# Row sums of the pruned right-hand columns in the prune phase: discard buffer and ordering of the ScalarE accumulation passes

A Trainium2 kernel in raw Bass, reviewed for correctness before it was run.

## The reference

~~~python
import numpy as np
import jax
import jax.numpy as jnp
def _softmax(x, axis=-1):
    return jax.nn.softmax(x, axis=axis)
def _gelu(x):
    return jax.nn.gelu(x, approximate=True)
def _silu(x):
    return jax.nn.silu(x)
def _sigmoid(x):
    return jax.nn.sigmoid(x)
def _layernorm(x, axis=-1, eps=1e-05):
    m = jnp.mean(x, axis=axis, keepdims=True)
    v = jnp.var(x, axis=axis, keepdims=True)
    return (x - m) / jnp.sqrt(v + eps)
def _scatter_add(tgt, idx, src, axis=0):
    return tgt.at[idx].add(src)
def _segment_sum(src, seg, n):
    return jax.ops.segment_sum(src, seg, n)
kernel_name = 'mk_adj_resnorm_d4_adj_r2_c8e243'
def setup_inputs(seed: int=0):
    np.random.seed(seed)
    _w = jnp.asarray
    def _rec_inputs():
        import jax
        import jax.numpy as jnp
        _gk = jax.random.key(seed)
        x = -0.000929 + 1 * jax.random.normal(jax.random.fold_in(_gk, 1), (4096, 64), jnp.float32)
        _a = jax.random.bernoulli(jax.random.fold_in(_gk, 2), 0.000976562, (4096, 4096))
        _a = jnp.logical_or(_a, jnp.swapaxes(_a, -1, -2))
        _a = jnp.logical_or(_a, jnp.eye(4096, dtype=bool))
        _af = _a.astype(jnp.float32)
        _af = _af * jax.random.uniform(jax.random.fold_in(_gk, 3), (4096, 4096), jnp.float32, 0.05, 1)
        adj = _af
        return (x, adj)
    x, adj = _rec_inputs()
    def _L0_gnn_setup():
        import jax, jax.numpy as jnp
        import numpy as np
        N = 8192
        F_IN = 64
        F_OUT = 64
        key = jax.random.key(seed)
        k1, k2, k3 = jax.random.split(key, 3)
        inp = jax.random.normal(k1, (N, F_IN), dtype=jnp.float32)
        adj = jax.random.uniform(k2, (N, N), dtype=jnp.float32)
        limit = np.sqrt(6.0 / (F_IN + F_OUT)).astype(np.float32)
        W = jax.random.uniform(k3, (F_IN, F_OUT), dtype=jnp.float32, minval=-limit, maxval=limit)
        b = jnp.zeros((F_OUT,), dtype=jnp.float32)
        return {'input': inp, 'adj': adj, 'W': W, 'b': b}
    _L0_gnn_all = _L0_gnn_setup()
    _L0_gnn_in = {k: v for k, v in _L0_gnn_all.items() if k in ('W', 'b')}
    del _L0_gnn_all
    def _L1_gnn_setup():
        import jax, jax.numpy as jnp
        import numpy as np
        N = 8192
        D_IN = 64
        D_OUT = 64
        EDGE_P = 0.002
        key = jax.random.key(seed)
        kx, ka, kw = jax.random.split(key, 3)
        X = jax.random.normal(kx, (N, D_IN), dtype=jnp.float32)
        adj = (jax.random.uniform(ka, (N, N)) < EDGE_P).astype(jnp.float32)
        W = jax.random.normal(kw, (D_OUT, 2 * D_IN), dtype=jnp.float32) * (1.0 / np.sqrt(2 * D_IN))
        return {'X': X, 'adj': adj, 'W': W}
    _L1_gnn_all = _L1_gnn_setup()
    _L1_gnn_in = {k: v for k, v in _L1_gnn_all.items() if k in ('W',)}
    del _L1_gnn_all
    def _L2_gnn_setup():
        import jax, jax.numpy as jnp
        import numpy as np
        N = 2048
        D = 64
        NUM_LAYERS = 2
        THETA0 = 0.000244
        THETA_MAX = 0.0003
        LAM = 0.1
        TAU = 1.0
        EPS = 1e-06
        H_DENSITY = 0.005
        def _safe_norm(x, axis):
            return jnp.sqrt(jnp.maximum(jnp.sum(x * x, axis=axis), 1e-16))
        def _layer(x, H, W, Theta, Wq, bq, Wv, bv, iteration):
            scale = D ** (-0.5)
            theta_base = THETA0 + (1.0 - np.exp(-LAM * iteration)) * (THETA_MAX - THETA0)
            th_comp = theta_base
            th_edge = min(theta_base, 0.8)
            th_node = min(theta_base, 0.7)
            structural = _safe_norm(x @ W, axis=1)
            Q = x @ Wq + bq
            V = x @ Wv + bv
            edge_feat = H.T @ V
            att = Q @ edge_feat.T * scale * H
            att = jax.nn.softmax(att, axis=1)
            att_scores = att.mean(axis=0)
            importance = 0.5 * structural + 0.5 * att_scores
            comp_scores = jax.nn.softmax(importance / TAU)
            comp_mask = comp_scores >= th_comp
            x_comp = x * comp_mask[:, None]
            nrm = jnp.maximum(_safe_norm(x_comp, axis=1), 1e-08)
            xn = x_comp / nrm[:, None]
            cos = xn @ xn.T
            edge_scores = jax.nn.softmax(cos * H / TAU, axis=1)
            edge_mask = (edge_scores >= th_edge) & comp_mask[:, None]
            H_pruned = H * edge_mask
            connectivity = H_pruned.sum(axis=1)
            feat_mag = _safe_norm(x_comp, axis=1)
            node_scores = jax.nn.softmax(connectivity * feat_mag / TAU)
            connected = (H_pruned * edge_mask).sum(axis=1) > 0
            node_mask = (node_scores >= th_node) & connected
            x_final = x_comp * node_mask[:, None]
            vdeg = jnp.maximum(H_pruned.sum(axis=1), EPS)
            edeg = jnp.maximum(H_pruned.sum(axis=0), EPS)
            dv_isqrt = 1.0 / jnp.sqrt(vdeg)
            de_inv = 1.0 / edeg
            transformed = x_final @ W
            agg = H_pruned.T * dv_isqrt[None, :] @ transformed
            agg = agg * de_inv[:, None]
            msg = dv_isqrt[:, None] * (H_pruned @ agg)
            msg = msg @ Theta
            return jax.nn.relu(msg)
        key = jax.random.key(seed)
        ks = jax.random.split(key, 8)
        xav = 0.125
        X = jax.random.normal(ks[0], (N, D), jnp.float32) * 0.05
        W = jax.random.normal(ks[1], (D, D), jnp.float32) * xav
        Theta = jax.random.normal(ks[2], (D, D), jnp.float32) * xav
        Wq = jax.random.normal(ks[3], (D, D), jnp.float32) * xav
        bq = jnp.zeros((D,), jnp.float32)
        Wv = jax.random.normal(ks[4], (D, D), jnp.float32) * xav
        bv = jnp.zeros((D,), jnp.float32)
        H = (jax.random.uniform(ks[7], (N, N)) < H_DENSITY).astype(jnp.float32)
        return {'X': X, 'W': W, 'Theta': Theta, 'Wq': Wq, 'bq': bq, 'Wv': Wv, 'bv': bv, 'H': H}
    _L2_gnn_all = _L2_gnn_setup()
    _L2_gnn_in = {k: v for k, v in _L2_gnn_all.items() if k in ('W', 'Theta', 'Wq', 'bq', 'Wv', 'bv')}
    del _L2_gnn_all
    def _L3_gnn_setup():
        import jax, jax.numpy as jnp
        import numpy as np
        N, D_IN, D_OUT = (4096, 64, 64)
        MAX_NEIGH = 100
        DECAY = 0.5
        key = jax.random.key(seed)
        k1, k2, k3, k4 = jax.random.split(key, 4)
        stdv = 1.0 / np.sqrt(D_OUT)
        inputs = {'input': jax.random.normal(k1, (N, D_IN), dtype=jnp.float32), 'adj': jax.random.randint(k2, (N, N), 0, 2).astype(jnp.float32), 'weight': jax.random.uniform(k3, (D_IN, D_OUT), minval=-stdv, maxval=stdv, dtype=jnp.float32), 'bias': jax.random.uniform(k4, (D_OUT,), minval=-stdv, maxval=stdv, dtype=jnp.float32)}
        return inputs
    _L3_gnn_all = _L3_gnn_setup()
    _L3_gnn_in = {k: v for k, v in _L3_gnn_all.items() if k in ('weight', 'bias')}
    del _L3_gnn_all
    return {'x': x, 'adj': adj, 'L0_gnn_W': _L0_gnn_in['W'], 'L0_gnn_b': _L0_gnn_in['b'], 'L1_gnn_W': _L1_gnn_in['W'], 'L2_gnn_W': _L2_gnn_in['W'], 'L2_gnn_Theta': _L2_gnn_in['Theta'], 'L2_gnn_Wq': _L2_gnn_in['Wq'], 'L2_gnn_bq': _L2_gnn_in['bq'], 'L2_gnn_Wv': _L2_gnn_in['Wv'], 'L2_gnn_bv': _L2_gnn_in['bv'], 'L3_gnn_weight': _L3_gnn_in['weight'], 'L3_gnn_bias': _L3_gnn_in['bias']}
def reference(x, adj, L0_gnn_W, L0_gnn_b, L1_gnn_W, L2_gnn_W, L2_gnn_Theta, L2_gnn_Wq, L2_gnn_bq, L2_gnn_Wv, L2_gnn_bv, L3_gnn_weight, L3_gnn_bias):
    import jax
    import jax.numpy as jnp
    def _L0_gnn_ref(input, adj, W, b):
        import jax, jax.numpy as jnp
        import numpy as np
        N = 8192
        F_IN = 64
        F_OUT = 64
        h = input @ W
        out = adj @ h + b
        return out
    def _L1_gnn_ref(X, adj, W):
        import jax, jax.numpy as jnp
        import numpy as np
        N = 8192
        D_IN = 64
        D_OUT = 64
        EDGE_P = 0.002
        deg = jnp.sum(adj, axis=1, keepdims=True)
        nb_agg = adj @ X / jnp.maximum(deg, 1.0)
        X_cat = jnp.concatenate([X, nb_agg], axis=1)
        out = X_cat @ W.T
        return jax.nn.relu(out)
    def _L2_gnn_ref(X, W, Theta, Wq, bq, Wv, bv, H):
        import jax, jax.numpy as jnp
        import numpy as np
        N = 2048
        D = 64
        NUM_LAYERS = 2
        THETA0 = 0.000244
        THETA_MAX = 0.0003
        LAM = 0.1
        TAU = 1.0
        EPS = 1e-06
        H_DENSITY = 0.005
        def _safe_norm(x, axis):
            return jnp.sqrt(jnp.maximum(jnp.sum(x * x, axis=axis), 1e-16))
        def _layer(x, H, W, Theta, Wq, bq, Wv, bv, iteration):
            scale = D ** (-0.5)
            theta_base = THETA0 + (1.0 - np.exp(-LAM * iteration)) * (THETA_MAX - THETA0)
            th_comp = theta_base
            th_edge = min(theta_base, 0.8)
            th_node = min(theta_base, 0.7)
            structural = _safe_norm(x @ W, axis=1)
            Q = x @ Wq + bq
            V = x @ Wv + bv
            edge_feat = H.T @ V
            att = Q @ edge_feat.T * scale * H
            att = jax.nn.softmax(att, axis=1)
            att_scores = att.mean(axis=0)
            importance = 0.5 * structural + 0.5 * att_scores
            comp_scores = jax.nn.softmax(importance / TAU)
            comp_mask = comp_scores >= th_comp
            x_comp = x * comp_mask[:, None]
            nrm = jnp.maximum(_safe_norm(x_comp, axis=1), 1e-08)
            xn = x_comp / nrm[:, None]
            cos = xn @ xn.T
            edge_scores = jax.nn.softmax(cos * H / TAU, axis=1)
            edge_mask = (edge_scores >= th_edge) & comp_mask[:, None]
            H_pruned = H * edge_mask
            connectivity = H_pruned.sum(axis=1)
            feat_mag = _safe_norm(x_comp, axis=1)
            node_scores = jax.nn.softmax(connectivity * feat_mag / TAU)
            connected = (H_pruned * edge_mask).sum(axis=1) > 0
            node_mask = (node_scores >= th_node) & connected
            x_final = x_comp * node_mask[:, None]
            vdeg = jnp.maximum(H_pruned.sum(axis=1), EPS)
            edeg = jnp.maximum(H_pruned.sum(axis=0), EPS)
            dv_isqrt = 1.0 / jnp.sqrt(vdeg)
            de_inv = 1.0 / edeg
            transformed = x_final @ W
            agg = H_pruned.T * dv_isqrt[None, :] @ transformed
            agg = agg * de_inv[:, None]
            msg = dv_isqrt[:, None] * (H_pruned @ agg)
            msg = msg @ Theta
            return jax.nn.relu(msg)
        x = X
        for it in range(NUM_LAYERS):
            x = _layer(x, H, W, Theta, Wq, bq, Wv, bv, it)
        return x
    def _L3_gnn_ref(input, adj, weight, bias):
        import jax, jax.numpy as jnp
        import numpy as np
        N, D_IN, D_OUT = (4096, 64, 64)
        MAX_NEIGH = 100
        DECAY = 0.5
        support = input @ weight
        mask = (adj != 0).astype(support.dtype)
        rank = jnp.cumsum(mask, axis=1)
        deg = rank[:, -1:]
        k = jnp.minimum(deg, float(MAX_NEIGH))
        pos = rank - (deg - k)
        w = mask * jnp.where(pos > 0, DECAY ** (k - pos), 0.0)
        out = w @ support + bias
        return out
    x = _layernorm(x + _L0_gnn_ref(x, adj, L0_gnn_W, L0_gnn_b), axis=-1)
    x = _layernorm(x + _L1_gnn_ref(x, adj, L1_gnn_W), axis=-1)
    x = _layernorm(x + _L2_gnn_ref(x, L2_gnn_W, L2_gnn_Theta, L2_gnn_Wq, L2_gnn_bq, L2_gnn_Wv, L2_gnn_bv, adj), axis=-1)
    x = _layernorm(x + _L3_gnn_ref(x, adj, L3_gnn_weight, L3_gnn_bias), axis=-1)
    return x
_drawn_inputs = setup_inputs
def setup_inputs(seed=0):
    import zlib
    import numpy as np
    out = dict(_drawn_inputs(seed))
    spreads = {'L0_gnn_b': (0.0, 0.1), 'L2_gnn_bq': (0.0, 0.1), 'L2_gnn_bv': (0.0, 0.1)}
    factors = {}
    for name, (base, spread) in spreads.items():
        noise = np.random.default_rng([zlib.crc32(name.encode()), seed]).standard_normal(out[name].shape)
        drawn = base * np.exp(spread * noise) if base else spread * noise
        out[name] = jnp.asarray(drawn.astype(out[name].dtype))
    for name, factor in factors.items():
        out[name] = (out[name] * factor).astype(out[name].dtype)
    return out
~~~

## The kernel before

This version failed with a data race:

~~~text
RaceCondition: Single-core race (core 0)
WRITE(rows) without proper synchronization with prior op WRITE(rows) which is Activation instruction #180, but this WRITE is only synchronized with Activation instructions through #179.
Prior Instruction I-6563 : ACT Activation wait:S[i0_prune_right_columns_pruned]>=1 out=[dt.float32@rows_set:[[1024, 128], [1, 1024]], dt.float32@mean_set+23:[[32, 128], [1, 1]]] in=[dt.float32@stream_set+15360:[[24576, 128], [1, 1024]], 0, 1, 0] func=ActivationFunctionType.Copy  update:S[i0_prune_right_columns_summed]++1
Current Instruction I-6567 : ACT Activation wait:S[i0_prune_right_columns_pruned]>=2 out=[dt.float32@rows_set:[[1024, 128], [1, 1024]], dt.float32@mean_set+24:[[32, 128], [1, 1]]] in=[dt.float32@stream_set+19456:[[24576, 128], [1, 1024]], 0, 1, 0] func=ActivationFunctionType.Copy  update:S[i0_prune_right_columns_summed]++1
~~~

Parts that the change does not touch are left out, as marked.

~~~python
import concourse.bass as bass
from concourse import mybir
from contextlib import ExitStack, contextmanager
import numpy as np
F32 = mybir.dt.float32
BF16 = mybir.dt.bfloat16
I32 = mybir.dt.int32
ALU = mybir.AluOpType
ACT = mybir.ActivationFunctionType
AX = mybir.AxisListType
P = 128
N = 4096
F = 64
NB = N // P
HALF = N // 2
HB = NB // 2
BANK = 512
LN_EPS = 1e-5
DEG_EPS = 1e-6
NORM_FLOOR = 1e-16
FEAT_FLOOR = 1e-8
NEG_HUGE = -3.0e38
REFUSE = 1.0e30
MAX_NEIGH = 100
ONE_EXPONENT = 2 ** 23
NOT_EDGE = 2 * MAX_NEIGH
THETAS = [0.000244 + (1.0 - float(np.exp(-0.1 * it))) * (0.0003 - 0.000244) for it in range(2)]
# ... lines 28 to 45 left out
def last_step(n, seq=range(32)):
    return Step(n, n, None, 1, seq)
def wait(e, sem, value):
    if isinstance(value, int) and value <= 0:
        return
    e.wait_ge(sem, value)
def build(nc, d):
    ctx = ExitStack()
    with ctx:
        def sb(name, shape, dt=F32):
            return ctx.enter_context(nc.sbuf_tensor(name, shape, dt))
        ps = ctx.enter_context(nc.psum_tensor("ps", [P, 8, BANK], F32))
        res = sb("res", [P, NB, F])
        moved = sb("moved", [P, NB, F])
        xw = sb("xw", [P, NB, F])
        spare = sb("spare", [P, 2, NB, F])
# ... lines 62 to 65 left out
        curT = sb("curT", [P, HALF])
        rows = sb("rows", [P, 2 * BANK])
        edgeT = sb("edgeT", [P, HALF])
        q2 = sb("query_twice", [P, N])
# ... lines 70 to 102 left out
        Hp = nc.dram_tensor("pruned", (NB, P, N), F32, kind="Internal").ap()
# ... lines 104 to 107 left out
        def phase(name, ahead=()):
            made = list(ahead)
            def sem(n):
                s = nc.alloc_semaphore(f"{name}_{n}")
# ... lines 112 to 117 left out
        def loads_ahead(name):
            return [nc.alloc_semaphore(f"{name}_row_block_loaded{s}") for s in range(4)]
# ... lines 120 to 154 left out
        def rows_to_columns(bank):
            in_slots = columns(bank).rearrange("p (j a i h) -> p j i a h", j=2, a=2, h=2)
            for m in range(8):
                last = nc.tensor.matmul(in_slots[:, m // 4, m % 4], rows[:, P * m:P * m + P], ident[:, 0::32],
                                        start=True, stop=True)
            return last
# ... lines 161 to 171 left out
        QB = NB // 4
# ... lines 173 to 226 left out
        def accumulate(block, sem, matrix_b, column_sums, moved_ready, banks_free, side={}, scalar_side={},
                       seq=range(NB), slots=(0, 1, 2, 3, 4, 5), resident=0, issued=0, loaded=(), lead=8, bank=0):
            SL = len(slots)
# ... lines 230 to 234 left out
            def _(sp):
                def body(t):
                    if t.k < max(resident, issued):
                        return
                    wait(sp, used, t.n - (SL - 1))
                    if column_sums:
                        wait(sp, added, t.n - (SL - 1))
                    sp.dma_start(slot[slots[t.k % SL]], matrix_b[t.block]).then_inc(loaded[t.k % SL], 16)
                row_blocks(sp, SL, lead, body, seq)
            @block.scalar
            def _(act):
                act.wait_ge(*moved_ready)
                def body(t):
                    wait(act, used, t.n - (SL - 1))
                    nc.scalar.activation(stage[:, t.k % SL, :], natural_block(moved, t.block), ACT.Copy)\
                        .then_inc(staged, 1)
                    if t.it is None and t.k in scalar_side:
# ... lines 252 to 283 left out
            def _(dve):
                def body(t):
                    src = slot[slots[t.k % SL]]
                    if t.k >= resident:
                        dve.wait_ge(loaded[t.k % SL], 16 * (t.turn(SL, resident) + 1))
                    wait(dve, added, t.n)
                    if t.it is None and t.k == 0:
                        nc.vector.tensor_copy(spare_block, src).then_inc(added, 1)
# ... lines 292 to 294 left out
        def edge_pass(block, sem, src, src_ready, begun=()):
# ... lines 296 to 311 left out
            def _(dve):
                v = nc.vector
                do = Chain(dve, chain)
                for k in range(4):
                    dve.wait_ge(v_ready, k + 1)
                    v.tensor_tensor(part(moved, k), part(nat4, k), per_feature(bv, QB), ALU.add).then_inc(v_taken, 1)
                dve.wait_ge(xw_ready, 1)
                v.tensor_copy(xw[:, :, :], nat4).then_inc(xw_taken, 1)
# ... lines 320 to 368 left out
        def take_rows(copy, base, groups, taken):
            for g in groups:
                copy(rows[32 * g:32 * g + 1, :], ps[32 * g:32 * g + 1, base:base + 2, :].rearrange("p a b -> p (a b)"))\
                    .then_inc(taken, 1)
        with phase("l0") as (block, sem):
# ... lines 374 to 421 left out
            def _(dve):
# ... lines 423 to 425 left out
                do(v.memset(centre_w[:, :], 0.0))
                do(v.memset(rows[:, :], 0.0))
                do(v.memset(ones[:, :], 1.0))
                do(v.memset(zeros_b[:, :], 0.0))
# ... lines 430 to 441 left out
                dve.wait_ge(h_ready, 1)
                v.tensor_copy(moved[:, :, :], nat4).then_inc(h_taken, 1)
            groups = (len(loads) + 2) // 3
            accumulate(block, sem, adjT_b, in_order, (h_taken, 1), (h_taken, 1),
# ... lines 446 to 452 left out
        with phase("l1") as (block, sem):
# ... lines 454 to 467 left out
            def _(dve):
# ... lines 469 to 474 left out
                norm.variances(dve, do)
                norm.scale(dve, do, moved, nat4, x_made)
                dve.wait_ge(x_made, 4)
                v.tensor_copy(res[:, :, :], moved[:, :, :]).then_inc(res_copied, 1)
                dve.wait_ge(deg_ready, 1)
                v.tensor_scalar(st["rdeg"][:, :], columns(4), 1.0, None, ALU.max).then_inc(deg_taken, 1)
# ... lines 481 to 486 left out
            def side(pe):
                pe.wait_ge(rows_taken, 4)
                rows_to_columns(4).then_inc(deg_ready, 1)
                pe.wait_ge(deg_taken, 1)
                fold(moved, fold4b).then_inc(fold_ready, 1)
                pe.wait_ge(fold_taken, 1)
                project(nat4b, curT, w1s).then_inc(self_ready, 1)
# ... lines 494 to 544 left out
        SOFT = ("part_max", "all_max", "bias_ready", "part_sum", "all_sum")
        SL3 = 3
        CHUNK = 2 * BANK
        NC = N // CHUNK
        held = [stream[:, s, :] for s in range(3)]
        prod = [stream[:, 3 + s, :] for s in range(3)]
        def score_products(pe, t, scores_ready, chunk_used, stationary, operands):
            for c in range(NC):
                if t.n == 0:
                    pe.wait_ge(*operands[c])
                slot = (NC * t.k + c) % SL3
                wait(pe, chunk_used, t.n * NC + (c - 2))
                rows_n = slice(P * t.block, P * t.block + P)
                for h in range(2):
# ... lines 559 to 572 left out
        def weighted_scores(dve, t, block_in, seen, scores_ready, chunk_used, max_ready, between=None):
            s = t.k % SL3
            for c in range(NC):
                slot = (NC * t.k + c) % SL3
                if between and c == NC - 1:
                    between()
# ... lines 579 to 581 left out
                nc.vector.tensor_tensor_reduce(
                    out=prod[s][:, cols], in0=ps[:, 2 * slot:2 * slot + 2, :].rearrange("p a b -> p (a b)"),
                    in1=block_in[:, cols], scale=1.0, scalar=NEG_HUGE, op0=ALU.mult, op1=ALU.max,
                    accum_out=mx4[:, s, c:c + 1]).then_inc(chunk_used, 1)
# ... lines 586 to 588 left out
        def exponentials(act, t, max_ready, exp_done):
            s = t.k % SL3
            act.wait_ge(max_ready, t.n + 1)
            nc.scalar.activation(prod[s], prod[s], ACT.Exp, bias=negmax[:, s:s + 1],
                                 accum_out=zsum[:, s:s + 1]).then_inc(exp_done, 1)
        for it in range(2):
            th = THETAS[it]
            last_it = it == 1
            with phase(f"i{it}_attend") as (block, sem):
                loaded = [sem(f"block_loaded{s}") for s in range(SL3)]
                scores_ready, chunk_used, max_ready = sem("scores_ready"), sem("chunk_used"), sem("max_ready")
                seen = sem("scores_seen")
# ... lines 601 to 603 left out
                R, LEAD = 3, 8
# ... lines 605 to 613 left out
                def _(sp):
                    def body(t):
                        if t.k >= R:
                            sp.wait_ge(chunk_used, t.n * NC - (SL3 - 1) * NC)
                            sp.dma_start(held[t.k % SL3], adj_b[t.block]).then_inc(loaded[t.k % SL3], 16)
                    row_blocks(sp, 3, LEAD, body, seq)
                @block.tensor
                def _(pe):
                    def column_sum(t):
                        s = t.k % SL3
                        pe.wait_ge(rz_ready, t.n + 1)
                        add_column_sums(rz[:, s:s + 1], prod[s]).then_inc(summed, 1)
                    def body(t):
                        score_products(pe, t, scores_ready, chunk_used, q2,
                                       ((edge_low, 1), (edge_low, 2), (edge_high, 1), (edge_high, 2)))
                        if t.n == 0:
                            column_sums_begin()
                        if t.n >= 2:
                            column_sum(t.back(2))
                    for n in range(NB):
                        body(last_step(n, seq))
                    column_sum(last_step(NB - 2, seq))
                    column_sum(last_step(NB - 1, seq))
                @block.vector
                def _(dve):
                    def reciprocal(t):
                        s = t.k % SL3
                        dve.wait_ge(exp_done, t.n + 1)
                        nc.vector.reciprocal(rz[:, s:s + 1], zsum[:, s:s + 1]).then_inc(rz_ready, 1)
                    def body(t):
                        if t.k >= R:
                            dve.wait_ge(loaded[t.k % SL3], 16 * (t.turn(SL3, R) + 1))
                        wait(dve, summed, t.n - 2)
                        weighted_scores(dve, t, held[t.k % SL3], seen, scores_ready, chunk_used, max_ready,
                                        (lambda: reciprocal(t.back(1))) if t.k >= 1 else None)
                    row_blocks(dve, 3, LEAD, body, seq)
                    reciprocal(last_step(NB - 1, seq))
                @block.scalar
                def _(act):
                    row_blocks(act, 3, LEAD, lambda t: exponentials(act, t, max_ready, exp_done), seq)
            with phase(f"i{it}_prune") as (block, sem):
                rows_taken, att_ready, chain = sem("rows_taken"), sem("att_ready"), sem("dve_step")
                comp_ready, mask_ready, masked = sem("comp_ready"), sem("mask_ready"), sem("nodes_masked")
                comp_sems = {n: sem("comp_" + n) for n in SOFT}
                @block.scalar
                def _(act):
                    take_rows(nc.scalar.copy, 6, (0, 1), rows_taken)
                    global_softmax_scalar(act, comp_sems)
                @block.gpsimd
                def _(pool):
                    global_softmax_pool(pool, comp_sems)
                @block.tensor
                def _(pe):
                    pe.wait_ge(rows_taken, 4)
                    rows_to_columns(0).then_inc(att_ready, 1)
                    pe.wait_ge(comp_ready, 1)
                    for c in range(HB):
                        for h in range(2):
                            b = 2 * c + h
                            last = nc.tensor.matmul(fold4b[F * h:F * h + F, P * c:P * c + P],
                                                    comp_b[:, b:b + 1].to_broadcast([P, F]), ident_b[:, :],
                                                    start=True, stop=True)
                        if c % 4 == 3:
                            last.then_inc(mask_ready, 1)
                @block.vector
                def _(dve):
                    v = nc.vector
                    do = Chain(dve, chain)
                    take_rows(v.tensor_copy, 6, (2, 3), rows_taken)
                    do(v.tensor_scalar(st["score"][:, :], st["struct"][:, :], 0.5, None, ALU.mult))
                    dve.wait_ge(att_ready, 1)
                    do(v.tensor_scalar(st["mean"][:, :], columns(0), 0.5 / N, None, ALU.mult))
                    do(v.tensor_tensor(st["score"][:, :], st["mean"][:, :], st["score"][:, :], ALU.add))
                    global_softmax_vector(dve, do, comp_sems)
                    do(v.tensor_scalar(st["comp"][:, :], st["score"][:, :], th, None, ALU.is_ge))
                    v.tensor_copy(comp_b[:, :], st["comp"][:, :]).then_inc(comp_ready, 1)
                    do(v.tensor_scalar(st["refuse"][:, :], st["comp"][:, :], -REFUSE, REFUSE, ALU.mult, ALU.add))
                    do(v.tensor_tensor(st["feat"][:, :], st["norm"][:, :], st["comp"][:, :], ALU.mult))
                    do(v.tensor_scalar(st["feat"][:, :], st["feat"][:, :], FEAT_FLOOR, None, ALU.max))
                    for k in range(4):
                        dve.wait_ge(mask_ready, k + 1)
                        v.tensor_tensor(bank_of(edgeT, k), bank_of(fold4b, k), bank_of(accT, k), ALU.mult)\
                            .then_inc(masked, 1)
                loaded = [sem(f"block_loaded{s}") for s in range(SL3)]
                stored = [sem(f"block_stored{s}") for s in range(SL3)]
                scores_ready, chunk_used, max_ready = sem("scores_ready"), sem("chunk_used"), sem("max_ready")
                seen = sem("scores_seen")
                exp_done, cut_ready = sem("exp_done"), sem("cut_ready")
                conn_right, conn_ready = st["mean"], sem("row_sums_added")
                kept_right, right_summed = sem("right_columns_kept"), sem("right_columns_summed")
                pruned, pruned_right = sem("left_columns_pruned"), sem("right_columns_pruned")
                LEFT = 3 * CHUNK
                unused = rows
                seq = [23, 24, 25, 26, 27, 28, 29, 30, 31, *range(23)]
                R, LEAD = 3, 11
                summed, rows_ready, deg_ready, inverse_ready, copies_ready, copies_taken = (
                    sem(n) for n in ("block_summed", "edge_sums_taken", "edge_sums_ready", "edge_inverse_ready",
                                     "inverse_copied", "inverse_taken"))
                moved_ready, deg_floor, deg_root = sem("moved_ready"), sem("deg_floor"), sem("deg_root")
                node_chain = sem("node_step")
                node_sems = {n: sem("node_" + n) for n in SOFT}
                chunk_loaded = [sem(f"chunk_loaded{s}") for s in range(3)]
                gathered, turned, aggT_taken, agg_turned, agg_scaled, scattered = (
                    sem(n) for n in ("gathered", "turned", "gathered_taken", "aggregate_turned",
                                     "aggregate_scaled", "scattered"))
                msg_taken, out_ready, out_taken = sem("msg_taken"), sem("out_ready"), sem("out_taken")
                next_ahead = loads_ahead("l3" if last_it else f"i{it + 1}_edge")
                norm = LayerNorm(sem) if last_it else None
                chunk_slot = [spare_block, slot[6], slot[7]]
                groups, CH = 8, 4
                by_place = accT[:, :].rearrange("p (m q r) -> p q m r", q=4, r=32)
                turned_pair = [stream[:, 2 * y:2 * y + 2, :].rearrange("p s n -> p (s n)") for y in range(3)]
                def first_row(c):
                    return (24 + 8 * c) % NB
                def place(n):
                    return (n + 8) % NB
                def buffer(t):
                    if t.k < R:
                        return held[(t.k + 2) % SL3]
                    return spare_block if t.k == R else held[(t.k + 1) % SL3]
                @block.sync
                def _(sp):
                    def store(t):
                        s = t.k % SL3
                        sp.wait_ge(pruned, t.n + 1)
                        sp.wait_ge(pruned_right, t.n + 1)
                        sp.dma_start(Hp[t.block], prod[s]).then_inc(stored[s], 16)
                    def load(t):
                        sp.dma_start(buffer(t), adj_b[t.block]).then_inc(loaded[t.k % SL3], 16)
                    def body(t):
                        if t.k >= SL3:
                            store(t.back(SL3))
                        if t.k in (3, 4, 5):
                            load(Step(t.n + 1, t.k + 1, None, 3, seq))
                        if t.k >= 7:
                            load(t)
                    load(Step(3, 3, None, 3, seq))
                    row_blocks(sp, 3, LEAD + 3, body, seq)
                    def load_chunk(x):
                        g, c = divmod(x, CH)
                        rows_c = slice(first_row(c), first_row(c) + 8)
                        sp.dma_start(chunk_slot[x % 3].rearrange("p (n j) -> p n j", n=8),
                                     Hp[rows_c].rearrange("n p j -> p n j")[:, :, BANK * g:BANK * g + BANK])\
                            .then_inc(chunk_loaded[x % 3], 16)
                    for s in range(SL3):
                        sp.wait_ge(stored[s], 16 * 3)
                    load_chunk(0)
                    store(last_step(NB - 3, seq))
                    for s, n in enumerate((6, 6, 5)):
                        sp.wait_ge(stored[s], 16 * n)
                    sp.wait_ge(scores_ready, NB * NC)
                    load_chunk(1)
                    store(last_step(NB - 2, seq))
                    for s, n in enumerate((9, 8, 8)):
                        sp.wait_ge(stored[s], 16 * n)
                    load_chunk(2)
                    store(last_step(NB - 1, seq))
                    for s in range(SL3):
                        sp.wait_ge(stored[s], 16 * len(range(s, NB, SL3)))
                    for x in range(3, groups * CH):
                        sp.wait_ge(gathered, x - 2)
                        sp.wait_ge(turned, x - 2)
                        load_chunk(x)
                    for done, slots_free in ((groups - 1, (2, 3)), (groups, (0, 1))):
                        sp.wait_ge(scattered, done)
                        for s in slots_free:
                            sp.dma_start(stream[:, s, :], adjT_b[NB - 1 - s] if last_it else adj_b[s]).then_inc(next_ahead[s], 16)
                @block.tensor
                def _(pe):
                    def column_sum(t):
                        pe.wait_ge(pruned, t.n + 1)
                        pe.wait_ge(pruned_right, t.n + 1)
                        add_column_sums(ones[:, :], prod[t.k % SL3]).then_inc(summed, 1)
                    def body(t):
                        score_products(pe, t, scores_ready, chunk_used, x2,
# ... lines 789 to 801 left out
                    def gather(x):
# ... lines 803 to 805 left out
                        if c == 0:
                            wait(pe, aggT_taken, g - 1)
                        if x == CH:
                            pe.wait_ge(copies_taken, 1)
                        for k in range(8):
                            h = k % 2
                            last = nc.tensor.matmul(ps[F * h:F * h + F, 4 + g % 2, :],
                                                    natural_block(moved, first_row(c) + k), src[:, k, :],
                                                    start=c == 0 and k < 2, stop=c == CH - 1 and k >= 6,
                                                    skip_group_check=True)
                        last.then_inc(gathered, 1)
                    def aggregate(g):
                        pe.wait_ge(aggT_taken, g + 1)
                        wait(pe, agg_scaled, 16 * g)
                        for b in range(16):
                            for q in range(4):
# ... lines 822 to 831 left out
                            for h in range(2):
                                src = turned_pair[(2 * g + h) % 3].rearrange("p (n b r) -> p n b r", n=16, r=32)
                                for q in range(4):
                                    r = slice(32 * q, 32 * q + 32)
                                    last = nc.tensor.matmul(ps[F * h:F * h + F, q, :], agg[g % 2][r, b, :],
                                                            src[r, :, b, :], start=g == 0 and b == 0,
                                                            stop=g == groups - 1 and b == 15, skip_group_check=True)
                        last.then_inc(scattered, 1)
                    for g in range(groups):
                        for c in range(CH):
                            gather(CH * g + c)
                            if c == 0 and g > 0:
                                scatter(g - 1)
                        if g == 0:
                            pe.wait_ge(inverse_ready, 1)
                            for q in range(4):
                                for o in range(4):
                                    last = nc.tensor.matmul(
                                        ps[32 * o:32 * o + 32, 5, P + NB * q:P + NB * q + NB],
                                        ident[:, 32 * q:32 * q + 32], st["var"][:, :], start=True, stop=True)
                            last.then_inc(copies_ready, 1)
                        aggregate(g)
                    scatter(groups - 1)
                    pe.wait_ge(msg_taken, 4)
                    for pair in ((0, 8), (24, 16)):
                        for k in range(8):
                            for n in pair:
                                h, m = divmod(place(n + k), 16)
                                last = nc.tensor.matmul(nat4b[:, n + k, :], accT[F * h:F * h + F, P * m:P * m + P],
                                                        theta[F * h:F * h + F, :], start=True, stop=True)
                        last.then_inc(out_ready, 1)
                @block.vector
                def _(dve):
                    def prune(t):
                        s = t.k % SL3
                        dve.wait_ge(exp_done, t.n + 1)
                        nc.vector.scalar_tensor_tensor(
                            out=cut[:, s:s + 1], in0=zsum[:, s:s + 1], scalar=th,
                            in1=st["refuse"][:, bass.ds(t.block, 1)], op0=ALU.mult, op1=ALU.add)\
                            .then_inc(cut_ready, 1)
                        dve.wait_ge(cut_ready, t.n + 1)
                        nc.vector.scalar_tensor_tensor(
                            out=prod[s][:, 0:LEFT], in0=prod[s][:, 0:LEFT], scalar=cut[:, s:s + 1],
                            in1=buffer(t)[:, 0:LEFT], op0=ALU.is_ge, op1=ALU.mult,
                            accum_out=st["conn"][:, bass.ds(t.block, 1)]).then_inc(pruned, 1)
                    def body(t):
                        s = t.k % SL3
                        if t.k >= R:
                            dve.wait_ge(loaded[s], 16 * (t.turn(SL3, R) + 1))
                        wait(dve, stored[s], t.turn(SL3) * 16)
                        wait(dve, summed, t.n - 2)
                        weighted_scores(dve, t, buffer(t), seen, scores_ready, chunk_used, max_ready)
                        if t.k == 0:
                            prune(t)
                        if t.k >= 2:
                            prune(t.back(1))
                    row_blocks(dve, 3, LEAD, body, seq)
                    prune(last_step(NB - 1, seq))
                    dve.wait_ge(pruned, NB)
                    dve.wait_ge(right_summed, NB)
                    v = nc.vector
                    v.tensor_tensor(st["conn"][:, :], st["conn"][:, :], conn_right[:, :], ALU.add)\
                        .then_inc(conn_ready, 1)
                    dve.wait_ge(conn_ready, 1)
                @block.gpsimd
                def _(pool):
                    def body(t):
                        s = t.k % SL3
                        right = prod[s][:, LEFT:N]
                        pool.wait_ge(cut_ready, t.n + 1)
                        nc.gpsimd.tensor_scalar(right, right, cut[:, s:s + 1], None, ALU.is_ge).then_inc(kept_right, 1)
                        pool.wait_ge(kept_right, t.n + 1)
                        nc.gpsimd.tensor_tensor(right, right, buffer(t)[:, LEFT:N], ALU.mult)\
                            .then_inc(pruned_right, 1)
                    for n in range(NB):
                        body(last_step(n, seq))
                @block.scalar
                def _(act):
                    def sum_right(t):
                        act.wait_ge(pruned_right, t.n + 1)
                        nc.scalar.activation(unused[:, :], prod[t.k % SL3][:, LEFT:N], ACT.Copy,
                                             accum_out=conn_right[:, bass.ds(t.block, 1)]).then_inc(right_summed, 1)
                    def body(t):
                        exponentials(act, t, max_ready, exp_done)
                        if t.k >= 1:
                            sum_right(t.back(1))
                    row_blocks(act, 3, LEAD, body, seq)
                    sum_right(last_step(NB - 1, seq))
                @block.scalar
                def _(act):
                    act.wait_ge(summed, NB)
                    take_rows(nc.scalar.copy, 6, (0, 1), rows_ready)
                    global_softmax_scalar(act, node_sems)
                    act.wait_ge(deg_floor, 1)
                    nc.scalar.activation(st["dv"][:, :], st["dv"][:, :], ACT.Sqrt).then_inc(deg_root, 1)
                    for g in range(groups):
                        act.wait_ge(gathered, CH * g + CH)
                        nc.scalar.copy(aggT[g % 2], ps[:, 4 + g % 2, :]).then_inc(aggT_taken, 1)
                        if g == 0:
                            act.wait_ge(copies_ready, 1)
                            nc.scalar.copy(inverse[:, :, :], ps[:, 5, P:2 * P].rearrange("p (q a) -> p a q", q=4))\
                                .then_inc(copies_taken, 1)
                            act.wait_ge(copies_taken, 1)
                        wait(act, scattered, g - 1)
                        for b in range(16):
                            if b % 8 == 0:
                                act.wait_ge(agg_turned, 2 * g + b // 8 + 1)
                            nc.scalar.activation(agg[g % 2][:, b, :], ps[:, 6 + b // 8, F * (b % 8):F * (b % 8) + F],
                                                 ACT.Copy, scale=inverse[:, slot_of_column_block(4 * g + b // 4), b % 4:b % 4 + 1])\
                                .then_inc(agg_scaled, 1)
                    act.wait_ge(scattered, groups)
                    for q in (0, 1):
                        nc.scalar.copy(by_place[:, q], ps[:, q, :].rearrange("p (m r) -> p m r", r=32))                            .then_inc(msg_taken, 1)
                    if last_it:
                        for k in range(4):
                            act.wait_ge(norm.centred, k + 1)
                            nc.scalar.activation(part(tmp, k), part(res, k), ACT.Square).then_inc(norm.squared, 1)
                @block.gpsimd
                def _(pool):
                    global_softmax_pool(pool, node_sems)
                @block.vector
                def _(dve):
                    v = nc.vector
                    do = Chain(dve, node_chain)
                    def turn(x):
                        dve.wait_ge(chunk_loaded[x % 3], 16 * (x // 3 + 1))
                        y = x // 2
                        if y >= 3:
                            dve.wait_ge(scattered, (y - 3) // 2 + 1)
                        v.transpose(turned_pair[y % 3][:, N * (x % 2):N * (x % 2) + N], chunk_slot[x % 3])\
                            .then_inc(turned, 1)
                    v.tensor_scalar(st["dv"][:, :], st["conn"][:, :], DEG_EPS, None, ALU.max).then_inc(deg_floor, 1)
                    do(v.tensor_tensor(st["score"][:, :], st["conn"][:, :], st["feat"][:, :], ALU.mult))
                    v.reduce_max(gl["gmax"][:, :], st["score"][:, :], AX.X).then_inc(node_sems["part_max"], 1)
                    dve.wait_ge(summed, NB)
                    take_rows(v.tensor_copy, 6, (2, 3), rows_ready)
                    dve.wait_ge(node_sems["all_max"], 1)
                    v.tensor_scalar(gl["gneg"][:, :], gl["gmaxall"][:, :], -1.0, None, ALU.mult)\
                        .then_inc(node_sems["bias_ready"], 1)
                    dve.wait_ge(deg_root, 1)
                    do(v.reciprocal(st["dv"][:, :], st["dv"][:, :]))
                    dve.wait_ge(deg_ready, 1)
                    do(v.tensor_scalar(st["var"][:, :], columns(5), DEG_EPS, None, ALU.max))
                    v.reciprocal(st["var"][:, :], st["var"][:, :]).then_inc(inverse_ready, 1)
                    dve.wait_ge(node_sems["all_sum"], 1)
                    do(v.reciprocal(gl["grec"][:, :], gl["gsumall"][:, :]))
                    do(v.tensor_scalar(st["score"][:, :], st["score"][:, :], gl["grec"][:, :], None, ALU.mult))
                    do(v.scalar_tensor_tensor(out=st["node"][:, :], in0=st["score"][:, :], scalar=th,
                                              in1=st["comp"][:, :], op0=ALU.is_ge, op1=ALU.mult))
                    do(v.scalar_tensor_tensor(out=st["node"][:, :], in0=st["conn"][:, :], scalar=0.0,
                                              in1=st["node"][:, :], op0=ALU.is_gt, op1=ALU.mult))
                    do(v.tensor_tensor(st["node"][:, :], st["node"][:, :], st["dv"][:, :], ALU.mult))
                    v.tensor_tensor(moved[:, :, :], xw[:, :, :], per_node(st["node"]), ALU.mult)\
                        .then_inc(moved_ready, 1)
                    for x in range(groups * CH):
                        turn(x)
                    dve.wait_ge(scattered, groups)
                    for q in (2, 3):
                        v.tensor_copy(by_place[:, q], ps[:, q, :].rearrange("p (m r) -> p m r", r=32))                            .then_inc(msg_taken, 1)
                    for i, ks in enumerate(((0, 1), (3, 2))):
                        dve.wait_ge(out_ready, i + 1)
# ... lines 993 to 1008 left out
        with phase("l3", next_ahead) as (block, sem):
# ... lines 1010 to 1016 left out
            SL, LATER = 4, 4
# ... lines 1018 to 1031 left out
            def _(dve):
# ... lines 1033 to 1035 left out
                for n in range(NB):
                    dve.wait_ge(loaded[n % SL], 16 * (n // SL + 1))
                    wait(dve, count_ready, NC * (n - (LATER - 2)))
                    if n == 0:
                        v.tensor_scalar(later[0], stream[:, 0, :], 0.0, None, ALU.not_equal).then_inc(counted, 1)
# ... lines 1041 to 1053 left out
            def _(pe):
# ... lines 1055 to 1059 left out
                def count(g):
                    n, q = divmod(g, NC)
                    if q == 0:
                        pe.wait_ge(counted, n + 1)
                    wait(pe, bits_made, g - 1)
                    for j in range(2):
                        out = ps[:, 2 * (g % 2) + j, :]
# ... lines 1067 to 1091 left out
            def _(act):
# ... lines 1093 to 1097 left out
                for g in range(chunks):
                    n, q = divmod(g, NC)
                    act.wait_ge(count_ready, g + 1)
                    if q == 0:
                        wait(act, summed, n - 1)
                    nc.scalar.activation(weight[n % 2].bitcast(I32)[:, CHUNK * q:CHUNK * q + CHUNK],
                                         ps[:, 2 * (g % 2):2 * (g % 2) + 2, :].rearrange("p a b -> p (a b)"),
# ... lines 1105 to 1107 left out
def kernel(**inputs):
# ... lines 1109 to 1124 left out
    d = {n: nc.dram_tensor(f"in_{n}", a.shape, F32, kind="ExternalInput").ap() for n, a in arrays.items()}
    d["out"] = nc.dram_tensor("out", (P, NB, F), F32, kind="ExternalOutput").ap()
# ... lines 1127 to 1130 left out
~~~

## The change

Pruning each 4096-wide row block is split: VectorE masks columns 0 to 3071, GpSimd masks columns 3072 to 4095, and ScalarE sums the right part with a Copy activation whose `accum_out` is the row sum. The elementwise result of that Copy is not needed. It now goes to the first half of `moved`, which is idle until the node-scaled features are written, so `rows` stays reserved for the column sums. Each ScalarE sum also waits for the previous one through `right_summed`, which orders successive writes of the discard buffer.

~~~diff
--- before.py
+++ after.py
@@ -702,9 +702,9 @@
                 conn_right, conn_ready = st["mean"], sem("row_sums_added")
                 kept_right, right_summed = sem("right_columns_kept"), sem("right_columns_summed")
                 pruned, pruned_right = sem("left_columns_pruned"), sem("right_columns_pruned")
                 LEFT = 3 * CHUNK
-                unused = rows
+                unused = moved[:, 0:16, :].rearrange("p n f -> p (n f)")
                 seq = [23, 24, 25, 26, 27, 28, 29, 30, 31, *range(23)]
                 R, LEAD = 3, 11
                 summed, rows_ready, deg_ready, inverse_ready, copies_ready, copies_taken = (
                     sem(n) for n in ("block_summed", "edge_sums_taken", "edge_sums_ready", "edge_inverse_ready",
@@ -908,9 +908,10 @@
                 @block.scalar
                 def _(act):
                     def sum_right(t):
                         act.wait_ge(pruned_right, t.n + 1)
-                        nc.scalar.activation(unused[:, :], prod[t.k % SL3][:, LEFT:N], ACT.Copy,
+                        wait(act, right_summed, t.n)
+                        nc.scalar.activation(unused, prod[t.k % SL3][:, LEFT:N], ACT.Copy,
                                              accum_out=conn_right[:, bass.ds(t.block, 1)]).then_inc(right_summed, 1)
                     def body(t):
                         exponentials(act, t, max_ready, exp_done)
                         if t.k >= 1:
~~~

## The check

The check is the build for the chip, then a run in the instruction-level simulator with its race detector on. The run must end, and the outputs must be finite and agree with the reference within bounds. The ways it can end:

A. it passes
B. a data race: two accesses to the same memory (SBUF, PSUM or DRAM) that nothing orders, a PSUM bank conflict among them
C. a semaphore race: a wait that different increments can meet, or an increment or clear that is not ordered with a wait and can change what the wait sees
D. deadlock or hang: instructions wait on each other for ever, whether the build finds the cycle, the simulator stops, or the run times out
E. NaN or inf turns up in an output or on the way
F. wrong values: finite, but they differ from the reference by more than the check allows
G. a read of memory that was never written or still holds another tile's data, or an access out of bounds
H. the build refuses the kernel: no space, an operand or instruction that the hardware rules do not allow, or a check of the builder such as low-precision accumulation
I. the chip stops the program with an error

## The review, before the run

**The reported race.** Each `sum_right` overwrites the same 1024 words. The new `wait(act, right_summed, t.n)` asks for 1 before trip 1, 2 before trip 2, and so on. Trip `t` is the (t+1)-th increment, so the wait can be met and covers the preceding write. There are 31 calls from `body` plus one at the end, which matches `dve.wait_ge(right_summed, NB)`. This write-after-write is closed.

**New home of the discard, `moved`.** In this phase the visible users are VectorE's `v.tensor_tensor(moved[:, :, :], xw[:, :, :], ...)` and the gather matmuls after it. VectorE has waited `right_summed >= 32` before that write. The values held from the edge pass appear dead by now, and a phase boundary separates those accesses. The view is 16 × 64 = 1024 contiguous fp32, the shape of `prod[..][:, LEFT:N]`. Safe.

**`rows`.** It now has only the `take_rows` writers, whose order the change leaves alone. Safe.

**`conn_right = st["mean"]`.** Each trip writes its own column, and the earlier run got past the first such write. VectorE adds the tile only after all 32 increments. Safe.

**`held` and `spare_block`.** `store` waits for both `pruned` and `pruned_right` before the next load reuses a buffer. k=4 takes k=0's slot after `store(0)`, and k=7 takes k=4's after `store(4)`. Safe.

**`prod[s]`, right quarter: least trusted.** Three slots rotate, and chunk c=3 of `weighted_scores(t)` writes `prod[s][:, 3072:4096]`. That is exactly the `LEFT:N` range that `sum_right(t-3)` reads on ScalarE. The waits on other engines in front of the overwrite, inside the loop, are these:

- `wait(dve, stored[s], t.turn(SL3) * 16)`: the store waited for `pruned` and `pruned_right`, not `right_summed`.
- `wait(dve, summed, t.n - 2)`: TensorE's `column_sum` waited for the same two semaphores.
- `loaded` and `scores_ready`: SP and TensorE take nothing from the ScalarE sums in the lines shown.
- `exp_done`: VectorE's only route to ScalarE inside the loop, taken in `prune`.

With t=3, ScalarE's order is exp0, exp1, sum0, exp2, sum1. VectorE runs scores0, prune0, scores1, scores2, prune1, scores3, prune2. Before scores3 the last ScalarE wait is in prune1, `exp_done >= 2`, which covers exp1. The read of `prod[0]` in sum0 is the next ScalarE instruction and is not covered.

The old error shows the same edge: it knew ScalarE through #179 (exp1), while sum0 was #180. Every later trip is short by the same one instruction, because `weighted_scores(t)` knows exp(t-2) and sum(t-3) follows it.

GpSimd gives no detour, since it waits only for `cut_ready` and `kept_right`. `right_summed` is waited on by ScalarE itself and by VectorE only after the loop. `weighted_scores` is shared with the attend phase and is not passed `right_summed`, so its hidden lines are unlikely to supply the wait.

In time, sum0 probably finishes well before scores3 reaches c=3. The detector follows semaphore knowledge, however: it flagged two writes of one in-order engine. It should report VectorE's write of `stream` against ScalarE's earlier read. The previous run stopped at sum1, probably before this overwrite was reached.

**Semaphores, hang.** The new wait is on an earlier increment of the same in-order engine, so it adds no cycle.

**Build, numerics.** The operands are SBUF fp32 with matching sizes. Left and right row sums are added once, and the discarded elements are finite.

Chances: A 8%, B 86%, C 1%, D 1%, E 0.5%, F 2%, G 0.5%, H 1%, I 0%.

Forecast: B

## The result

The version failed with a data race.

~~~text
RaceCondition: Single-core race (core 0)
WRITE(stream) without proper synchronization with prior op READ(stream) which is Activation instruction #180, but this WRITE is only synchronized with Activation instructions through #179.
Prior Instruction I-6563 : ACT Activation wait:S[i0_prune_right_columns_pruned]>=1 out=[dt.float32@moved_set:[[2048, 128], [1, 1024]], dt.float32@mean_set+23:[[32, 128], [1, 1]]] in=[dt.float32@stream_set+15360:[[24576, 128], [1, 1024]], 0, 1, 0] func=ActivationFunctionType.Copy  update:S[i0_prune_right_columns_summed]++1
Current Instruction I-6120 : DVE TENSOR_TENSOR_REDUCE_MULT_MAX out=[dt.float32@stream_set+15360:[[24576, 128], [1, 1024]], dt.float32@mx4_set+3:[[12, 128], [1, 1]]] in=[dt.float32@ps_set:[[4096, 128], [1, 1024]], dt.float32@spare_set+3072:[[4096, 128], [1, 1024]], -300000000000000000000000000000000000000, 1] isa_opcode=174 verify=True op_name=TENSOR_TENSOR_REDUCE_MULT_MAX rd1_en=True subdim=0 shape=CustomDveShape.TTSS imm2=0.0 row=1 perf_max=0 stateful=False 
~~~

## The repair

A later version passed the same check. Against the failing version:

~~~diff
--- before.py
+++ after.py
@@ -874,18 +874,19 @@
                             out=prod[s][:, 0:LEFT], in0=prod[s][:, 0:LEFT], scalar=cut[:, s:s + 1],
                             in1=buffer(t)[:, 0:LEFT], op0=ALU.is_ge, op1=ALU.mult,
                             accum_out=st["conn"][:, bass.ds(t.block, 1)]).then_inc(pruned, 1)
                     def body(t):
                         s = t.k % SL3
                         if t.k >= R:
                             dve.wait_ge(loaded[s], 16 * (t.turn(SL3, R) + 1))
                         wait(dve, stored[s], t.turn(SL3) * 16)
                         wait(dve, summed, t.n - 2)
+                        wait(dve, right_summed, t.n - 2)
                         weighted_scores(dve, t, buffer(t), seen, scores_ready, chunk_used, max_ready)
                         if t.k == 0:
                             prune(t)
                         if t.k >= 2:
                             prune(t.back(1))
                     row_blocks(dve, 3, LEAD, body, seq)
                     prune(last_step(NB - 1, seq))
                     dve.wait_ge(pruned, NB)
                     dve.wait_ge(right_summed, NB)
~~~

## Why

**The fault.** In the prune phase `prod[s]` has three slots, and one reader of each slot does not report back, before the refill, to the engine that refills it. In `sum_right`, ScalarE reads `prod[t.k % SL3][:, LEFT:N]` and increments `right_summed`. Three trips later `weighted_scores` on VectorE writes the same words through `out=prod[s][:, cols]`, with c=3. In the failing version VectorE waits on `right_summed` only after the loop, at `dve.wait_ge(right_summed, NB)`.

**Matching the message to the code.**

- `prod[0]` is `stream[:, 3, :]`, so it starts at 3 × 4096 = 12288. Adding LEFT = 3072 gives 15360, the `stream_set+15360` of both instructions.
- The prior read writes `mean_set+23`. Column 23 is `seq[0]`, so this is the sum of trip 0.
- The current write has `mx4_set+3`, which is s=0, c=3. Its `in1` lies in `spare`, which `buffer(t)` returns only for `t.k == R`, so this is trip 3.

**Order of events.** ScalarE runs exp0, exp1, sum0, exp2, sum1. VectorE runs scores0, prune0, scores1, scores2, prune1, scores3. The last thing VectorE learns from ScalarE before scores3 is `dve.wait_ge(exp_done, t.n + 1)` in prune1. That proves exp1, and sum0 is the next instruction. This is the tool's "through #179" against #180.

The other waits give no detour. `stored[s]` and `summed` come from SP and TensorE, which waited for `pruned` and `pruned_right`. Those two say that the data may be read, not that ScalarE has read it. From trip 3 onward the gap repeats: scores(t) knows exp(t-2), while sum(t-3) follows it.

The missing wait was already absent from the kernel before the change. That run stopped at an earlier conflict on `rows`, with the same instruction, I-6563, as the prior one.

**The repair.** The whole difference is one line, `wait(dve, right_summed, t.n - 2)`, placed before `weighted_scores`. At trip 3 it asks for 1, which is sum0. In general it asks that sums 0 to t-3 be done, and sum(t-3) is the one that read the slot about to be overwritten. For t ≤ 2 the helper skips it or there is nothing to wait for.

The increment is attached to the reading activation, so this is a real order and not a silenced check. It cannot close a cycle. Sum(t-3) needs prune(t-3) and exp(t-2), and their VectorE work precedes trip t in code order.

**Unrelated lines.** The move of `unused` into `moved` and `wait(act, right_summed, t.n)` deal with the discard buffer. The repaired version keeps both. The wait orders ScalarE's own writes, and neither line makes VectorE wait for a sum.

**Not settled.** The failing run reports only the first conflict, so the repeat on later trips is counted from the code. No run shows whether `wait(act, right_summed, t.n)` alone, with the discard left in `rows`, would have served equally well with the repair.

## On a chip

Nothing on a chip would order the two accesses: the Trainium skill's page "Trainium Architecture — The Big Picture" says that the engines run in parallel and that unsynchronised access to the same memory is a real hazard. If ScalarE fell far enough behind, new score products would enter the row sum in `conn_right` and so the node scores and degrees. By the code sum0 follows directly on exp1 once `pruned_right` allows it, while VectorE must first run prune1, wait for the store of trip 0 and write three chunks, so harm in ordinary timing is unlikely; no chip run is shown.

## The review in hindsight

The review forecast B and named the exact pair of accesses. The deciding step was to list the waits on other engines in front of the overwrite and ask what each one proves about the ScalarE read: "the store waited for `pruned` and `pruned_right`, not `right_summed`". It then interleaved both engines for trip 3 and found that prune1 covers exp1 while "The read of `prod[0]` in sum0 is the next ScalarE instruction and is not covered."

It also used the earlier tool message well: #179 and #180 there already showed that the semaphore chain from `exp_done` through VectorE and GpSimd proves exp1 and stops one instruction short of sum0. It separated likely timing from proven order, noting that sum0 probably finishes early but that the detector follows semaphores.

The assumption that the hidden lines of `weighted_scores` add no wait was marked as such and rested on the function not being passed `right_summed`. The result bears it out. No real flaw shows.

## What to carry to other kernels

When a buffer rotates through slots, list every reader of a slot, and check that the engine which refills it waits for something that proves each reader's completion. A semaphore that tells several readers they may start says nothing about when any one of them has finished, and the completion of a reader on another engine is no substitute unless that engine had waited, directly or through others, for the first one to finish.

When a race report is fixed by moving one operand or ordering one write, check the same instruction's other operands too: the detector stops at the first conflict, and here the same activation was the prior instruction of the next one.
